# A change to a kernel

A Trainium2 kernel in raw Bass for eight cores. Each change is traced through the code before it is run; then its result is given, and at the end why.

## The inputs

From the reference program:

~~~python
kernel_name = 'mk_xattn_ffn_d1_seqx_r8_5d8995'
~~~

The reference program's inputs, by name, type and shape, before any split over the cores:

~~~text
x: float32 [64, 64, 128]
ctx_1024: float32 [64, 64, 128]
mask_1xSxS2_bf1: bool [1, 64, 64]
L0_xattn_w_q: float32 [128, 128]
L0_xattn_w_k: float32 [128, 128]
L0_xattn_w_v: float32 [128, 128]
L0_xattn_w_p: float32 [128, 128]
L0_xattn_w_o: float32 [128, 128]
L0_xattn_b_u: float32 [16, 8]
L0_xattn_b_v: float32 [16, 8]
L0_ffn_Wg: float32 [128, 8]
L0_ffn_bg: float32 [8]
L0_ffn_W1: float32 [8, 128, 128]
L0_ffn_b1: float32 [8, 128]
L0_ffn_W2: float32 [8, 128, 128]
L0_ffn_b2: float32 [8, 128]
~~~

## The kernel

This version passes the check below.

~~~python
from contextlib import ExitStack
import concourse.bass as bass
from concourse import mybir
F32 = mybir.dt.float32
BF16 = mybir.dt.bfloat16
U8 = mybir.dt.uint8
ALU = mybir.AluOpType
ACT = mybir.ActivationFunctionType
AX = mybir.AxisListType.X
CORES = 8
B, T, D = 64, 64, 128
H, DK = 16, 8
E = 8
NB = B // CORES
NT = NB * T // 128
NU = 2 * NT
HU = H // 2
W = HU * T
GROW = W + 1
PAIRS = H // 4
VU = W // 4 + 2 * DK
EPS = 1e-5
SCALE = float(DK) ** -0.5
NEG = 1e30
REFUSED = 2.0 ** 100
PARTS = 96
C_IDENT, C_HEAD, C_REACH, C_ORDER, C_PE, C_ONES, C_EXPERT, C_END = 0, 128, 136, 200, 208, 272, 336, 344
W_Q, W_V, W_P, W_BIAS, W_BG, W_END = 0, 128, 256, 512, 516, 524
PE_ORDER = [
    ("warm", 10), ("xT", 0), ("pos", 0), ("q", 0), ("k", 0), ("k", 1), ("G", 0), ("xT", 1), ("G", 1), ("q", 1),
    ("G", 2), ("G", 3), ("v", 0), ("G", 4), ("G", 5), ("S", 0), ("G", 6), ("G", 7), ("S", 1), ("S", 2), ("T", 0),
    ("S", 3), ("S", 4), ("T", 1), ("S", 5), ("PV", 0), ("T", 2), ("S", 6), ("T", 3), ("proj", 0), ("S", 7),
    ("PV", 1), ("T", 4), ("T", 5), ("x2T", 0), ("proj", 1), ("gate", 0), ("T", 6), ("PV", 2), ("bias", 0), ("U", 0),
    ("x2T", 1), ("proj", 2), ("gate", 1), ("T", 7), ("mask", 0), ("mask", 1), ("PV", 3), ("ohT", 0),
    ("bias", 1), ("U", 1), ("x2T", 2), ("gate", 2), ("proj", 3), ("mask", 2), ("mask", 3), ("Y", 0), ("Y", 1),
    ("bias", 2), ("U", 2), ("x2T", 3), ("gate", 3), ("ohT", 1), ("mask", 4), ("mask", 5), ("Y", 2), ("Y", 3),
    ("bias", 3), ("U", 3), ("ohT", 2), ("mask", 6), ("mask", 7), ("Y", 4), ("Y", 5), ("ohT", 3), ("Y", 6), ("Y", 7),
]
DVE_ORDER = [
    ("stats1", 0), ("ln1", 0), ("stats1", 1), ("pblk", 0), ("pblk", 1), ("ln1", 1), ("gm", 0), ("gm", 1),
    ("qu", 0), ("qu", 1), ("gm", 2), ("any", 0), ("gm", 3), ("qu", 2), ("gm", 4), ("gm", 5), ("qu", 3), ("add", 0),
    ("max", 0), ("gm", 6), ("gm", 7), ("add", 1), ("max", 1), ("add", 2), ("add", 3), ("max", 2), ("max", 3),
    ("add", 4), ("max", 4), ("add", 5), ("rden", 0), ("att", 0), ("max", 5), ("add", 6), ("x1", 0), ("max", 6),
    ("bn2", 0), ("aggr2", 0), ("vare2", 0), ("add", 7), ("ln2", 0), ("rden", 1), ("att", 1), ("max", 7), ("x1", 1),
    ("logit", 0), ("bn2", 1), ("top", 0), ("aggr2", 1), ("key", 0), ("vare2", 1), ("first", 0), ("neg", 0),
    ("ln2", 1), ("rden", 2), ("att", 2), ("oh", 0), ("logit", 1), ("top", 1), ("x1", 2), ("key", 1), ("bn2", 2),
    ("first", 1), ("aggr2", 2), ("neg", 1), ("vare2", 2), ("rden", 3), ("att", 3), ("ln2", 2), ("x1", 3),
    ("bn2", 3), ("logit", 2), ("aggr2", 3), ("top", 2), ("vare2", 3), ("key", 2), ("first", 2), ("neg", 2),
    ("ln2", 3), ("oh", 1), ("oh", 2), ("logit", 3), ("top", 3), ("key", 3), ("first", 3), ("neg", 3), ("oh", 3),
    ("y", 0), ("y", 1), ("y", 2), ("y", 3),
]
ACT_ORDER = [
    ("xTe", 0), ("qv", 0), ("qv", 1), ("xTe", 1), ("kblk", 0), ("kblk", 1), ("qv", 2), ("kblk", 2), ("qv", 3),
    ("kblk", 3), ("val", 0), ("kblk", 4), ("kblk", 5), ("kblk", 6), ("kblk", 7), ("exp", 0), ("pT", 0), ("exp", 1),
    ("pT", 1), ("exp", 2), ("exp", 3), ("pT", 2), ("exp", 4), ("pT", 3), ("exp", 5), ("pT", 4), ("exp", 6),
    ("x2e", 0), ("pT", 5), ("pT", 6), ("exp", 7), ("x2e", 1), ("pT", 7), ("gelu", 0), ("gelu", 1), ("ohe", 0),
    ("x2e", 2), ("gelu", 2), ("gelu", 3), ("x2e", 3), ("ohe", 1), ("gelu", 4), ("gelu", 5), ("ohe", 2),
    ("gelu", 6), ("gelu", 7), ("ohe", 3),
]
POOL_ORDER = [
    ("root1", 0), ("root1", 1), ("mask", 0), ("bias", 0), ("block", 0), ("sub", 0), ("sub", 1), ("sub", 2), ("sub", 3),
    ("sub", 4), ("sub", 5), ("root2", 0), ("sub", 6), ("sub", 7), ("root2", 1), ("root2", 2), ("root2", 3),
]
MISC_READ = {"x2T": "x2T", "gate": "logit", "ohT": "ohT"}
MISC = [item for item in PE_ORDER if item[0] in MISC_READ]
def xattn_moe_kernel(nc, x, kin, wts, cst, mask, b12_in, late, w1_in, w2_in, out):
    x_t = x.rearrange("(n p) d -> p n d", p=128)
    o_t = out.rearrange("(n p) d -> n p d", p=128)
    g_dram = nc.dram_tensor("shifted_rows", (NU, 128, GROW), F32, kind="Internal").ap()
    ctx = ExitStack()
    with ctx:
        def sb(name, shape, dt=F32):
            return ctx.enter_context(nc.sbuf_tensor(name, shape, dt))
        k_in = sb("k_in", [128, D + NB * T])
        wk = k_in[:, 0:D]
        ctxT = k_in[:, D:]
        wt = sb("wt", [128, W_END])
        wq, wv = wt[:, W_Q:W_V], wt[:, W_V:W_P]
        wp = wt[:, W_P:W_BIAS]
        b_uv = wt[:, W_BIAS:W_BG]
        bg_row = wt[:, W_BG:W_END]
        cs = sb("cs", [128, C_END])
        ident = cs[:, C_IDENT:C_HEAD]
        head_of = cs[:, C_HEAD:C_REACH]
        reach = cs[:, C_REACH:C_ORDER]
        order = cs[:, C_ORDER:C_PE]
        pe_rev = cs[:, C_PE:C_ONES]
        ones = cs[:, C_ONES:C_EXPERT].rearrange("p (hh c) -> p hh c", hh=2)
        expert = cs[0:PARTS, C_EXPERT:C_END]
        mask_u = sb("mask_u", [128, T], U8)
        b12 = sb("b12", [PARTS, 2 * D])
        lt = sb("lt", [128, D + E])
        wo, wg = lt[:, 0:D], lt[:, D:]
        w1 = sb("w1", [128, E * D])
        w2 = sb("w2", [128, E * D])
        x_in = sb("x_in", [128, NT, D])
        mask_f = sb("mask_f", [128, T])
        mask_neg = sb("mask_neg", [T, T], BF16)
        ident_h = sb("ident_h", [128, 128], BF16)
        query_of = sb("query_of", [T, 2, T], BF16)
        any_key = sb("any_key", [128, 4])
        part_hi = sb("part_hi", [PARTS, 2 * D], BF16)
        part_mid = sb("part_mid", [PARTS, 2 * D], BF16)
        rest_1 = sb("rest_1", [PARTS, 2 * D])
        rest_2 = sb("rest_2", [PARTS, 2 * D])
        b_parts = sb("b_parts", [PARTS, 2 * D], BF16)
        by_expert = sb("by_expert", [PARTS, E, 128], BF16)
        mhalf = sb("mhalf", [128, NT])
        stats = sb("stats", [128, NT, 6])
        mv = sb("mv", [128, NT, 2])
        vare = sb("vare", [128, NT])
        rstd = sb("rstd", [128, NT])
        xn = sb("xn", [128, NT, D])
        xT = sb("xT", [128, NB * T])
        qu = sb("qu", [128, 2, NT, 2, T])
        qv = sb("qv", [128, 2, NT, 2, T])
        kblk = sb("kblk", [128, 2, NT, HU, T])
        pblk = sb("pblk", [128, 2, HU, T])
        val = sb("val", [128, NB, 2 * VU])
        g_sb = sb("g_sb", [128, NU, GROW])
        bd = sb("bd", [128, NU, W])
        sc = sb("sc", [128, NU, HU, T])
        top_s = sb("top_s", [128, NU, HU])
        probT = sb("probT", [128, NU, 4, 128])
        rden = sb("rden", [128, NT, 128])
        attT = sb("attT", [128, NT, 128])
        x1 = sb("x1", [128, NT, D])
        stats2 = sb("stats2", [128, NT, 6])
        mv2 = sb("mv2", [128, NT, 2])
        vare2 = sb("vare2", [128, NT])
        rstd2 = sb("rstd2", [128, NT])
        xn2 = sb("xn2", [128, NT, D])
        x2T = sb("x2T", [128, NT, 128])
        logit = sb("logit", [128, NT, E])
        top = sb("top", [128, NT])
        key = sb("key", [128, NT, E])
        first = sb("first", [128, NT])
        onehot = sb("onehot", [128, NT, PARTS], BF16)
        ohT = sb("ohT", [PARTS, NT, 128], BF16)
        refused = sb("refused", [128, NT, E], BF16)
        hm = sb("hm", [128, NT, E, 128])
        y = sb("y", [128, NT, D])
        warm = sb("warm", [128, 128], BF16)
        warm_act = sb("warm_act", [128, 1])
        ps = ctx.enter_context(nc.psum_tensor("ps", [128, 8, 512], F32))
        score_ps = [ps[:, 0, :], ps[:, 1, :]]
        turn_ps = [ps[:, 2, :], ps[:, 3, :]]
        hid_ps = [[ps[:, c, :] for c in pair] for pair in ((4, 5), (2, 3))]
        y_ps = [ps[:, c, 0:128] for c in (0, 7)]
        misc_ps = ps[:, 6, :]
        tile_ps = [ps[:, c, :] for c in (7, 5, 7, 1)]
        pv_ps = [bank[:, 0:128] for bank in tile_ps]
        den_ps = [bank[:, 128:256] for bank in tile_ps]
        proj_ps = [bank[:, 256:256 + D] for bank in tile_ps]
        val_ps = ps[:, 0, :].rearrange("p (b pr d) -> p b pr d", b=NB, d=DK)
        k_ps = [ps[:, c, 0:256].rearrange("p (hh n j) -> p hh n j", hh=2, n=2) for c in (1, 5)]
        q_ps = [ps[:, c, 0:256].rearrange("p (hh n i) -> p hh n i", hh=2, n=2) for c in (4, 6)]
        xT_ps = [ps[:, c, 0:256] for c in (6, 7)]
        pos_ps = ps[:, 7, 0:2 * T].rearrange("p (hh c) -> p hh c", hh=2)
        warm_ps = ps[:, 3, :]
        names = """x_in0 x_in1 k_in wts cst mask_in b12_in late w1_in w2_in out
            warm zero_q zero_val zero_g zero_oh mhalf mask_f mask_neg query_of ident_h any
            part_hi rest_1 part_mid rest_2 b_parts by_expert
            stats mv vare rstd xn xT_ps xT k_ps kblk pos_ps pblk v_ps val q_ps qv qu
            G_ps gm S_ps sum_s top_s sub prob turned probT pv rden att proj x1 stats2 mv2 vare2 rstd2 xn2
            x2T_ps x2T gate logit top key first refused onehot ohT_ps ohT U hm Y y""".split()
        names += [f"{what}{u}" for what in ("g_out", "bd") for u in range(NU)]
        S = {n: ctx.enter_context(nc.semaphore("s_" + n)) for n in names}
        block = ctx.enter_context(nc.Block())
        @block.sync
        def _(sp):
            sp.dma_start(x_in[:, 0:2, :], x_t[:, 0:2, :]).then_inc(S["x_in0"], 16)
            sp.dma_start(cs[:], cst).then_inc(S["cst"], 16)
            sp.dma_start(x_in[:, 2:4, :], x_t[:, 2:4, :]).then_inc(S["x_in1"], 16)
            sp.dma_start(k_in[:], kin).then_inc(S["k_in"], 16)
            sp.dma_start(mask_u[:], mask).then_inc(S["mask_in"], 16)
            for dst, src, done in ((lt[:], late, "late"), (w1[:], w1_in, "w1_in"), (b12[:], b12_in, "b12_in"),
                                   (w2[:], w2_in, "w2_in")):
                sp.dma_start(dst, src).then_inc(S[done], 16)
            def g_store(units):
                first, last = units[0], units[-1] + 1
                sp.wait_ge(S["gm"], last)
                sp.wait_ge(S["zero_g"], 1)
                sp.dma_start(g_dram[first:last].rearrange("u p c -> p u c"), g_sb[:, first:last, :])\
                  .then_inc(S[f"g_out{first}"], 16)
            def g_shift(units):
                first, last = units[0], units[-1] + 1
                sp.wait_ge(S[f"g_out{first}"], 16)
                halves = g_dram[first:last].rearrange("u (bp i) c -> bp u (i c)", bp=2)[:, :, T - 1:T - 1 + T * (GROW - 1)]
                for bp in range(2):
                    sp.dma_start(bd[64 * bp:64 * bp + 64, first:last, :],
                                 halves[bp].rearrange("u (i c) -> i u c", c=GROW - 1)).then_inc(S[f"bd{first}"], 16)
            g_store([0])
            g_store([1])
            g_shift([0])
            g_store([2, 3])
            g_shift([1])
            for n in range(2, NT):
                g_store([2 * n, 2 * n + 1])
                g_shift([2 * n - 2, 2 * n - 1])
            g_shift([NU - 2, NU - 1])
            for n in range(NT):
                sp.wait_ge(S["y"], n + 1)
                sp.dma_start(o_t[n], y[:, n, :]).then_inc(S["out"], 16)
            sp.wait_ge(S["out"], 16 * NT)
        @block.gpsimd
        def _(pool):
            pool.memset(warm[:], 0.0).then_inc(S["warm"], 1)
            for blk in (qv, qu):
                pool.memset(blk[:], 0.0).then_inc(S["zero_q"], 1)
            pool.memset(mhalf[:], -0.5).then_inc(S["mhalf"], 1)
            pool.memset(g_sb[:, :, W:GROW], 0.0).then_inc(S["zero_g"], 1)
            pool.memset(onehot[:], 0.0).then_inc(S["zero_oh"], 1)
            for what, n in POOL_ORDER:
                if what == "root1":
                    pool.wait_ge(S["vare"], n + 1)
                    pool.wait_ge(S["mhalf"], 1)
                    two = slice(2 * n, 2 * n + 2)
                    pool.tensor_tensor(rstd[:, two], vare[:, two], mhalf[:, two], ALU.pow).then_inc(S["rstd"], 1)
                elif what == "mask":
                    pool.wait_ge(S["mask_in"], 16)
                    pool.tensor_copy(mask_f[:], mask_u[:]).then_inc(S["mask_f"], 1)
                    pool.wait_ge(S["mask_f"], 1)
                    pool.tensor_scalar(mask_neg[:], mask_f[0:T, :], 1.0, NEG, ALU.subtract, ALU.mult)\
                        .then_inc(S["mask_neg"], 1)
                    pool.wait_ge(S["cst"], 16)
                    for bp in range(2):
                        pool.tensor_copy(query_of[:, bp, :], ident[0:T, 0:T]).then_inc(S["query_of"], 1)
                    pool.wait_ge(S["query_of"], 2)
                    pool.tensor_copy(ident_h[:], ident).then_inc(S["ident_h"], 1)
                elif what == "bias":
                    pool.wait_ge(S["b12_in"], 16)
                    pool.tensor_copy(part_hi[:], b12[:]).then_inc(S["part_hi"], 1)
                    pool.wait_ge(S["part_hi"], 1)
                    pool.tensor_tensor(rest_1[:], b12[:], part_hi[:], ALU.subtract).then_inc(S["rest_1"], 1)
                    pool.wait_ge(S["rest_1"], 1)
                    pool.tensor_copy(part_mid[:], rest_1[:]).then_inc(S["part_mid"], 1)
                    pool.wait_ge(S["part_mid"], 1)
                    pool.tensor_tensor(rest_2[:], rest_1[:], part_mid[:], ALU.subtract).then_inc(S["rest_2"], 1)
                    pool.wait_ge(S["rest_2"], 1)
                    pool.tensor_copy(b_parts[:], rest_2[:]).then_inc(S["b_parts"], 1)
                    pool.wait_ge(S["b_parts"], 1)
                    pool.tensor_copy(b_parts[32:64, :], part_mid[32:64, :]).then_inc(S["b_parts"], 1)
                    pool.wait_ge(S["b_parts"], 2)
                    pool.tensor_copy(b_parts[0:32, :], part_hi[0:32, :]).then_inc(S["b_parts"], 1)
                    pool.wait_ge(S["b_parts"], 3)
                elif what == "block":
                    pool.wait_ge(S["cst"], 16)
                    pool.tensor_copy(by_expert[:], expert.unsqueeze(2).broadcast_to([PARTS, E, 128]))\
                        .then_inc(S["by_expert"], 1)
                elif what == "sub":
                    u = n
                    pool.wait_ge(S["top_s"], u + 1)
                    pool.wait_ge(S["sum_s"], u + 1)
                    pool.tensor_tensor(sc[:, u, :, :], sc[:, u, :, :],
                                       top_s[:, u, :].unsqueeze(2).broadcast_to([128, HU, T]), ALU.subtract)\
                        .then_inc(S["sub"], 1)
                elif what == "root2":
                    pool.wait_ge(S["vare2"], n + 1)
                    pool.tensor_tensor(rstd2[:, n:n + 1], vare2[:, n:n + 1], mhalf[:, n:n + 1], ALU.pow)\
                        .then_inc(S["rstd2"], 1)
        @block.scalar
        def _(act):
            act.dma_start(wt[:], wts).then_inc(S["wts"], 16)
            act.wait_ge(S["warm"], 1)
            act.activation(warm_act[:], warm[:, 0:1], ACT.Exp)
            for what, n in ACT_ORDER:
                u = n
                if what == "kblk":
                    half, n = divmod(n, HU // 2)
                    act.wait_ge(S["k_ps"], half + 1)
                    act.wait_ge(S["cst"], 16)
                    for v in (2 * n, 2 * n + 1):
                        act.activation(kblk[:, :, 2 * half:2 * half + 2, v, :], k_ps[half], ACT.Copy,
                                       scale=head_of[:, v:v + 1]).then_inc(S["kblk"], 1)
                elif what == "val":
                    act.wait_ge(S["v_ps"], n + 1)
                    act.wait_ge(S["zero_val"], 1)
                    of_pair = val[:].rearrange("p b (u c) -> p (b u) c", c=VU)[:, :, 0:W // 4]\
                        .rearrange("p bu (q c) -> p bu q c", q=PAIRS)
                    for h2 in range(2):
                        r = slice(64 * h2, 64 * h2 + 64)
                        act.activation(of_pair[r, :, :, h2 * DK:(h2 + 1) * DK],
                                       val_ps[r, :, :, :].rearrange("p b (u q) d -> p (b u) q d", u=2), ACT.Copy)\
                           .then_inc(S["val"], 1)
                elif what == "xTe":
                    act.wait_ge(S["xT_ps"], n + 1)
                    act.activation(xT[:, 256 * n:256 * n + 256], xT_ps[n], ACT.Copy).then_inc(S["xT"], 1)
                elif what == "qv":
                    h, hh = divmod(n, 2)
                    act.wait_ge(S["q_ps"], h + 1)
                    act.wait_ge(S["wts"], 16)
                    act.wait_ge(S["zero_q"], 1)
                    for bp in range(2):
                        r = slice(64 * bp, 64 * bp + 64)
                        act.activation(qv[r, hh, 2 * h:2 * h + 2, bp, :], q_ps[h][r, hh, :, :], ACT.Identity,
                                       bias=b_uv[r, 2 + hh:3 + hh]).then_inc(S["qv"], 1)
                elif what == "exp":
                    act.wait_ge(S["sub"], u + 1)
                    act.activation(sc[:, u, :, :], sc[:, u, :, :], ACT.Exp, scale=SCALE).then_inc(S["prob"], 1)
                elif what == "pT":
                    act.wait_ge(S["turned"], u + 1)
                    act.activation(probT[:, u, :, :], turn_ps[u % 2].rearrange("p (q t) -> p q t", q=4), ACT.Copy)\
                        .then_inc(S["probT"], 1)
                elif what == "x2e":
                    act.wait_ge(S["x2T_ps"], n + 1)
                    act.activation(x2T[:, n, :], misc_ps[:, 0:128], ACT.Copy).then_inc(S["x2T"], 1)
                elif what == "ohe":
                    act.wait_ge(S["ohT_ps"], n + 1)
                    act.activation(ohT[:, n, :], misc_ps[0:PARTS, 0:128], ACT.Copy).then_inc(S["ohT"], 1)
                elif what == "gelu":
                    t, half = divmod(n, 2)
                    act.wait_ge(S["U"], n + 1)
                    act.activation(hm[:, t, 4 * half:4 * half + 4, :].rearrange("p e t -> p (e t)"),
                                   hid_ps[t % 2][half], ACT.Gelu).then_inc(S["hm"], 1)
        @block.vector
        def _(dve):
            dve.memset(val[:], 0.0).then_inc(S["zero_val"], 1)
            for what, n in DVE_ORDER:
                u = n
                if what == "stats1":
                    dve.wait_ge(S[f"x_in{n}"], 16)
                    for t in (2 * n, 2 * n + 1):
                        dve.bn_stats(stats[:, t, :], x_in[:, t, :]).then_inc(S["stats"], 1)
                    for t in (2 * n, 2 * n + 1):
                        dve.wait_ge(S["stats"], t + 1)
                        dve.bn_aggr(mv[:, t, :], stats[:, t, :]).then_inc(S["mv"], 1)
                    dve.wait_ge(S["mv"], 2 * (n + 1))
                    two = slice(2 * n, 2 * n + 2)
                    dve.tensor_scalar(vare[:, two], mv[:, two, 1], EPS, None, ALU.add).then_inc(S["vare"], 1)
                elif what == "ln1":
                    dve.wait_ge(S["rstd"], n + 1)
                    for t in (2 * n, 2 * n + 1):
                        dve.tensor_scalar(xn[:, t, :], x_in[:, t, :], mv[:, t, 0:1], rstd[:, t:t + 1],
                                          ALU.subtract, ALU.mult).then_inc(S["xn"], 1)
                elif what == "pblk":
                    dve.wait_ge(S["pos_ps"], 1)
                    dve.tensor_tensor(pblk[:, n, :, :], pos_ps[:, n, :].unsqueeze(1).broadcast_to([128, HU, T]),
                                      head_of.unsqueeze(2).broadcast_to([128, HU, T]), ALU.mult).then_inc(S["pblk"], 1)
                elif what == "qu":
                    h, hh = divmod(n, 2)
                    dve.wait_ge(S["q_ps"], h + 1)
                    dve.wait_ge(S["qv"], 4 * (h + 1))
                    dve.wait_ge(S["wts"], 16)
                    dve.wait_ge(S["zero_q"], 2)
                    for bp in range(2):
                        r = slice(64 * bp, 64 * bp + 64)
                        dve.tensor_scalar(qu[r, hh, 2 * h:2 * h + 2, bp, :], q_ps[h][r, hh, :, :], b_uv[r, hh:hh + 1],
                                          None, ALU.add).then_inc(S["qu"], 1)
                elif what == "gm":
                    dve.wait_ge(S["G_ps"], u + 1)
                    dve.tensor_tensor(g_sb[:, u, 0:W].rearrange("p (h c) -> p h c", h=HU),
                                      turn_ps[u % 2].rearrange("p (h c) -> p h c", h=HU),
                                      reach.unsqueeze(1).broadcast_to([128, HU, T]), ALU.mult).then_inc(S["gm"], 1)
                elif what == "any":
                    dve.wait_ge(S["mask_f"], 1)
                    dve.tensor_reduce(any_key[:, 0:1], mask_f[:], AX, ALU.max).then_inc(S["any"], 1)
                    dve.wait_ge(S["any"], 1)
                    dve.reciprocal(any_key[:, 1:2], any_key[:, 0:1]).then_inc(S["any"], 1)
                    dve.wait_ge(S["any"], 2)
                    dve.tensor_tensor(any_key[:, 2:3], any_key[:, 0:1], any_key[:, 1:2], ALU.mult).then_inc(S["any"], 1)
                elif what == "add":
                    dve.wait_ge(S["S_ps"], u + 1)
                    dve.wait_ge(S[f"bd{u if u < 2 else u // 2 * 2}"], 32)
                    dve.tensor_tensor(sc[:, u, :, :].rearrange("p h j -> p (h j)"), score_ps[u % 2],
                                      bd[:, u, :], ALU.add).then_inc(S["sum_s"], 1)
                elif what == "max":
                    dve.wait_ge(S["sum_s"], u + 1)
                    dve.tensor_reduce(top_s[:, u, :], sc[:, u, :, :], AX, ALU.max).then_inc(S["top_s"], 1)
                elif what == "rden":
                    dve.wait_ge(S["pv"], n + 1)
                    dve.reciprocal(rden[:, n, :], den_ps[n]).then_inc(S["rden"], 1)
                elif what == "att":
                    dve.wait_ge(S["rden"], n + 1)
                    dve.tensor_tensor(attT[:, n, :], pv_ps[n], rden[:, n, :], ALU.mult).then_inc(S["att"], 1)
                elif what == "x1":
                    dve.wait_ge(S["proj"], n + 1)
                    dve.wait_ge(S["any"], 3)
                    dve.scalar_tensor_tensor(x1[:, n, :], proj_ps[n], any_key[:, 2:3], x_in[:, n, :], ALU.mult, ALU.add)\
                       .then_inc(S["x1"], 1)
                elif what == "bn2":
                    dve.wait_ge(S["x1"], n + 1)
                    dve.bn_stats(stats2[:, n, :], x1[:, n, :]).then_inc(S["stats2"], 1)
                elif what == "aggr2":
                    dve.wait_ge(S["stats2"], n + 1)
                    dve.bn_aggr(mv2[:, n, :], stats2[:, n, :]).then_inc(S["mv2"], 1)
                elif what == "vare2":
                    dve.wait_ge(S["mv2"], n + 1)
                    dve.tensor_scalar(vare2[:, n:n + 1], mv2[:, n, 1:2], EPS, None, ALU.add).then_inc(S["vare2"], 1)
                elif what == "ln2":
                    dve.wait_ge(S["rstd2"], n + 1)
                    dve.tensor_scalar(xn2[:, n, :], x1[:, n, :], mv2[:, n, 0:1], rstd2[:, n:n + 1],
                                      ALU.subtract, ALU.mult).then_inc(S["xn2"], 1)
                elif what == "logit":
                    dve.wait_ge(S["gate"], n + 1)
                    dve.tensor_tensor(logit[:, n, :], misc_ps[:, 0:E], bg_row, ALU.add).then_inc(S["logit"], 1)
                elif what == "top":
                    dve.wait_ge(S["logit"], n + 1)
                    dve.tensor_reduce(top[:, n:n + 1], logit[:, n, :], AX, ALU.max).then_inc(S["top"], 1)
                elif what == "key":
                    dve.wait_ge(S["top"], n + 1)
                    dve.scalar_tensor_tensor(key[:, n, :], logit[:, n, :], top[:, n:n + 1], order,
                                             ALU.is_equal, ALU.mult).then_inc(S["key"], 1)
                elif what == "first":
                    dve.wait_ge(S["key"], n + 1)
                    dve.tensor_reduce(first[:, n:n + 1], key[:, n, :], AX, ALU.max).then_inc(S["first"], 1)
                elif what == "neg":
                    dve.wait_ge(S["first"], n + 1)
                    dve.tensor_scalar(refused[:, n, :], key[:, n, :], first[:, n:n + 1], -REFUSED,
                                      ALU.not_equal, ALU.mult).then_inc(S["refused"], 1)
                elif what == "oh":
                    dve.wait_ge(S["first"], n + 1)
                    dve.wait_ge(S["zero_oh"], 1)
                    dve.tensor_scalar(onehot[:, n, :].rearrange("p (part e) -> p part e", part=3)[:, :, 0:E],
                                      key[:, n, :].unsqueeze(1).broadcast_to([128, 3, E]), first[:, n:n + 1], None,
                                      ALU.is_equal)\
                       .then_inc(S["onehot"], 1)
                elif what == "y":
                    dve.wait_ge(S["Y"], 2 * (n + 1))
                    dve.tensor_tensor(y[:, n, :], y_ps[n % 2], x1[:, n, :], ALU.add).then_inc(S["y"], 1)
        @block.tensor
        def _(pe):
            pe.wait_ge(S["warm"], 1)
            for what, n in PE_ORDER:
                u = n
                if what in MISC_READ:
                    m = MISC.index((what, n))
                    if m:
                        before, t = MISC[m - 1]
                        pe.wait_ge(S[MISC_READ[before]], t + 1)
                    else:
                        pe.wait_ge(S["qv"], 8)
                        pe.wait_ge(S["qu"], 8)
                if what == "warm":
                    for _ in range(n):
                        pe.matmul(warm_ps, warm[:], warm[:].unsqueeze(1).broadcast_to([128, 4, 128]), start=True, stop=True)
                elif what == "k":
                    pe.wait_ge(S["k_in"], 16)
                    of_parity = ctxT.rearrange("p (n bp j) -> p n bp j", n=NT, bp=2)
                    for hh in range(2):
                        for bp in range(2):
                            last = pe.matmul(k_ps[n][64 * bp:64 * bp + 64, hh, :, :], wk[:, 64 * hh:64 * hh + 64],
                                             of_parity[:, 2 * n:2 * n + 2, bp, :], start=True, stop=True)
                    last.then_inc(S["k_ps"], 1)
                elif what == "pos":
                    pe.wait_ge(S["wts"], 16)
                    pe.wait_ge(S["cst"], 16)
                    for hh in range(2):
                        last = pe.matmul(pos_ps[:, hh, :], wp[:, 128 * hh:128 * hh + 128], pe_rev, start=True, stop=True)
                    last.then_inc(S["pos_ps"], 1)
                elif what == "v":
                    pe.wait_ge(S["k_in"], 16)
                    pe.wait_ge(S["wts"], 16)
                    for b in range(NB):
                        for h2 in range(2):
                            last = pe.matmul(val_ps[64 * h2:64 * h2 + 64, b, :, :], ctxT[:, b * T:(b + 1) * T],
                                             wv.rearrange("k (pr h2 d) -> k pr h2 d", h2=2, d=DK)[:, :, h2, :],
                                             start=True, stop=True)
                    last.then_inc(S["v_ps"], 1)
                elif what == "xT":
                    pe.wait_ge(S["xn"], 2 * (n + 1))
                    pe.wait_ge(S["cst"], 16)
                    if n:
                        pe.wait_ge(S["pblk"], 2)
                    for t in range(2):
                        last = pe.transpose(xT_ps[n][:, 128 * t:128 * t + 128], xn[:, 2 * n + t, :], ident)
                    last.then_inc(S["xT_ps"], 1)
                elif what == "q":
                    pe.wait_ge(S["wts"], 16)
                    pe.wait_ge(S["xT"], n + 1)
                    if n:
                        pe.wait_ge(S["xT"], 1)
                    of_parity = xT[:].rearrange("p (n bp i) -> p n bp i", n=NT, bp=2)
                    for hh in range(2):
                        for bp in range(2):
                            last = pe.matmul(q_ps[n][64 * bp:64 * bp + 64, hh, :, :], wq[:, 64 * hh:64 * hh + 64],
                                             of_parity[:, 2 * n:2 * n + 2, bp, :], start=True, stop=True)
                    last.then_inc(S["q_ps"], 1)
                elif what == "G":
                    t, hh = divmod(u, 2)
                    pe.wait_ge(S["qv"], 4 * (t // 2) + 2 * (hh + 1))
                    pe.wait_ge(S["pblk"], hh + 1)
                    if u >= 2:
                        pe.wait_ge(S["gm"], u - 1)
                    pe.matmul(turn_ps[u % 2], qv[:, hh, t, :, :].rearrange("p b i -> p (b i)"),
                              pblk[:, hh, :, :].rearrange("p h c -> p (h c)"), start=True, stop=True)\
                      .then_inc(S["G_ps"], 1)
                elif what == "S":
                    t, hh = divmod(u, 2)
                    pe.wait_ge(S["qu"], 4 * (t // 2) + 2 * (hh + 1))
                    pe.wait_ge(S["kblk"], HU * (t // 2 + 1))
                    if u == 0:
                        pe.wait_ge(S["val"], 2)
                    if u == 1:
                        pe.wait_ge(S["kblk"], HU)
                    if u >= 2:
                        pe.wait_ge(S["sum_s"], u - 1)
                    pe.matmul(score_ps[u % 2], qu[:, hh, t, :, :].rearrange("p b i -> p (b i)"),
                              kblk[:, hh, t, :, :].rearrange("p h j -> p (h j)"), start=True, stop=False)
                    pe.wait_ge(S["mask_neg"], 1)
                    pe.wait_ge(S["query_of"], 2)
                    pe.matmul(score_ps[u % 2], query_of[:].rearrange("q b i -> q (b i)"),
                              mask_neg[:].unsqueeze(1).broadcast_to([T, HU, T]), start=False, stop=True)\
                      .then_inc(S["S_ps"], 1)
                elif what == "T":
                    pe.wait_ge(S["prob"], u + 1)
                    if u < 2:
                        pe.wait_ge(S["gm"], NU)
                    else:
                        pe.wait_ge(S["probT"], u - 1)
                    flat = sc[:, u, :, :].rearrange("p h j -> p (h j)")
                    for q in range(4):
                        last = pe.transpose(turn_ps[u % 2][:, 128 * q:128 * q + 128], flat[:, 128 * q:128 * q + 128], ident)
                    last.then_inc(S["turned"], 1)
                elif what == "PV":
                    pe.wait_ge(S["probT"], 2 * (n + 1))
                    pe.wait_ge(S["val"], 2)
                    if n == 0:
                        pe.wait_ge(S["xT"], 2)
                    elif n == 1:
                        pe.wait_ge(S["kblk"], 2 * HU)
                    elif n == 2:
                        pe.wait_ge(S["x1"], 1)
                    else:
                        pe.wait_ge(S["sum_s"], NU)
                    rows = [slice(32 * q, 32 * q + 32) for q in range(PAIRS)]
                    for hh in range(2):
                        for q in range(PAIRS):
                            pe.matmul(den_ps[n][rows[q], :], ones[:, hh, :], probT[:, 2 * n + hh, q, :],
                                      start=(hh == 0), stop=(hh == 1))
                    for bp in range(2):
                        for hh in range(2):
                            for q in range(PAIRS):
                                at = hh * (W // 4) + 32 * q
                                last = pe.matmul(pv_ps[n][rows[q], 64 * bp:64 * bp + 64], val[:, 2 * n + bp, at:at + 32],
                                                 probT[:, 2 * n + hh, q, 64 * bp:64 * bp + 64],
                                                 start=(hh == 0), stop=(hh == 1))
                    last.then_inc(S["pv"], 1)
                elif what == "proj":
                    pe.wait_ge(S["att"], n + 1)
                    pe.wait_ge(S["late"], 16)
                    pe.matmul(proj_ps[n], attT[:, n, :], wo, start=True, stop=True).then_inc(S["proj"], 1)
                elif what == "x2T":
                    pe.wait_ge(S["xn2"], n + 1)
                    pe.transpose(misc_ps[:, 0:128], xn2[:, n, :], ident).then_inc(S["x2T_ps"], 1)
                elif what == "gate":
                    pe.wait_ge(S["x2T"], n + 1)
                    pe.matmul(misc_ps[:, 0:E], x2T[:, n, :], wg, start=True, stop=True).then_inc(S["gate"], 1)
                elif what == "ohT":
                    pe.wait_ge(S["onehot"], n + 1)
                    pe.wait_ge(S["ident_h"], 1)
                    pe.matmul(misc_ps[0:PARTS, 0:128], onehot[:, n, :], ident_h[:], start=True, stop=True)\
                      .then_inc(S["ohT_ps"], 1)
                elif what == "bias":
                    pe.wait_ge(S["b_parts"], 3)
                    pe.wait_ge(S["by_expert"], 1)
                    if n == 0:
                        pe.wait_ge(S["qv"], 4)
                        pe.wait_ge(S["qu"], 4)
                        pe.wait_ge(S["x1"], 2)
                    elif n == 1:
                        pe.wait_ge(S["probT"], NU)
                    else:
                        pe.wait_ge(S["hm"], 2 * (n - 1))
                    for half in range(2):
                        pe.matmul(hid_ps[n % 2][half], b_parts[:, 0:D],
                                  by_expert[:, 4 * half:4 * half + 4, :].rearrange("p e t -> p (e t)"),
                                  start=True, stop=False, skip_group_check=True)
                elif what == "U":
                    pe.wait_ge(S["w1_in"], 16)
                    pe.wait_ge(S["x2T"], n + 1)
                    for e in range(E):
                        pe.matmul(hid_ps[n % 2][e // 4][:, 128 * (e % 4):128 * (e % 4) + 128],
                                  w1[:, e * D:(e + 1) * D], x2T[:, n, :], start=False, stop=False, skip_group_check=True)
                elif what == "mask":
                    t, half = divmod(u, 2)
                    pe.wait_ge(S["refused"], t + 1)
                    pe.wait_ge(S["ident_h"], 1)
                    for e in range(4):
                        at = 4 * half + e
                        last = pe.matmul(hid_ps[t % 2][half][:, 128 * e:128 * e + 128],
                                         refused[:, t, at:at + 1].broadcast_to([128, 128]), ident_h[:],
                                         start=False, stop=True, skip_group_check=True)
                    last.then_inc(S["U"], 1)
                elif what == "Y":
                    t, half = divmod(u, 2)
                    pe.wait_ge(S["w2_in"], 16)
                    if half == 0 and t >= 2:
                        pe.wait_ge(S["y"], t - 1)
                    elif half == 0 and t == 1:
                        pe.wait_ge(S["x1"], 3)
                    elif half == 0:
                        pe.wait_ge(S["sum_s"], NU - 1)
                    pe.wait_ge(S["hm"], u + 1)
                    for e in range(4 * half, 4 * half + 4):
                        last = pe.matmul(y_ps[t % 2], hm[:, t, e, :], w2[:, e * D:(e + 1) * D], start=(e == 0), stop=False)
                    if half:
                        pe.wait_ge(S["ohT"], t + 1)
                        last = pe.matmul(y_ps[t % 2], ohT[:, t, :], b_parts[:, D:2 * D], start=False, stop=True)
                    last.then_inc(S["Y"], 1)
def constants():
    import numpy as np
    p = np.arange(128)
    cst = np.zeros((128, C_END), np.float32)
    cst[:, C_IDENT:C_HEAD] = np.eye(128)
    cst[p, C_HEAD + p // DK % HU] = 1.0
    cst[:, C_REACH:C_ORDER] = np.arange(T)[None, :] >= T - 1 - p[:, None] % T
    cst[:, C_ORDER:C_PE] = E - np.arange(E)
    cst[:, C_EXPERT:C_END] = p[:, None] % (PARTS // 3) == np.arange(E)[None, :]
    theta = np.arange(T, dtype=np.float32)[:, None] / np.float32(10000.0) ** (
        np.arange(0, D, 2, dtype=np.float32) / np.float32(D))
    enc = np.stack([np.sin(theta), np.cos(theta)], axis=-1).reshape(T, D)
    cst[:, C_PE:C_ONES] = enc[::-1].T
    for h2 in range(2):
        for hh in range(2):
            at = C_ONES + 32 * hh + 2 * DK * hh + DK * h2
            cst[64 * h2:64 * h2 + 64, at:at + DK] = 1
    return cst
def kernel(x, ctx_1024, mask_1xSxS2_bf1, L0_xattn_w_q, L0_xattn_w_k, L0_xattn_w_v, L0_xattn_w_p, L0_xattn_w_o,
           L0_xattn_b_u, L0_xattn_b_v, L0_ffn_Wg, L0_ffn_bg, L0_ffn_W1, L0_ffn_b1, L0_ffn_W2, L0_ffn_b2):
    import numpy as np
    import concourse.bacc as bacc
    from concourse.bass_utils import run_bass_kernel_spmd
    f = lambda a: np.asarray(a)
    halves = lambda a: np.tile(f(a).reshape(2, HU * DK).T, (2, 1))
    wp2 = np.tile(f(L0_xattn_w_p).reshape(D, 2, 1, HU * DK), (1, 1, 2, 1)).reshape(D, 2 * 128)
    wo_rows = f(L0_xattn_w_o).reshape(2, PAIRS, 2 * DK, D).transpose(1, 0, 2, 3).reshape(D, D)
    b12 = np.zeros((3, PARTS // 3, 2 * D), np.float32)
    b12[:, 0:E, :] = np.concatenate([f(L0_ffn_b1), f(L0_ffn_b2)], axis=1)
    b12 = b12.reshape(PARTS, 2 * D)
    mask = np.tile(f(mask_1xSxS2_bf1)[0].view(np.uint8), (2, 1))
    same = {
        "wts": np.concatenate([f(L0_xattn_w_q), f(L0_xattn_w_v), wp2, halves(L0_xattn_b_u), halves(L0_xattn_b_v),
                               np.tile(f(L0_ffn_bg)[None, :], (128, 1))], axis=1),
        "cst": constants(),
        "mask": mask,
        "b12": b12,
        "late": np.concatenate([wo_rows, f(L0_ffn_Wg)], axis=1),
        "w1": f(L0_ffn_W1).transpose(1, 0, 2).reshape(D, E * D),
        "w2": f(L0_ffn_W2).transpose(1, 0, 2).reshape(D, E * D),
    }
    xs = f(x).reshape(CORES, NB * T, D)
    cs = f(ctx_1024).reshape(CORES, NB * T, D)
    maps = []
    for c in range(CORES):
        own = {"x": xs[c], "kin": np.concatenate([f(L0_xattn_w_k), cs[c].T], axis=1)}
        maps.append({"in_" + name: np.ascontiguousarray(a) for name, a in (own | same).items()})
    nc = bacc.Bacc("TRN2", target_bir_lowering=False, num_devices=CORES)
    args = [nc.dram_tensor("in_" + name, maps[0]["in_" + name].shape, mybir.dt.from_np(maps[0]["in_" + name].dtype),
                           kind="ExternalInput").ap()
            for name in ("x", "kin", "wts", "cst", "mask", "b12", "late", "w1", "w2")]
    args.append(nc.dram_tensor("out", (NB * T, D), F32, kind="ExternalOutput").ap())
    xattn_moe_kernel(nc, *args)
    r = run_bass_kernel_spmd(nc, maps, core_ids=list(range(CORES)))
    return np.concatenate([r.results[c]["out"] for c in range(CORES)], axis=0).reshape(B, T, D)
~~~

## The check

Each version is built for the chip and then run in the instruction-level simulator with its race detector on. The run must end, and the outputs must be finite and agree with the reference within bounds. A version can fail by a data race, a semaphore race, a deadlock, NaN or inf, wrong values, a read of memory that it has not written, or a refusal by the build. The simulator fills memory that was never written with NaN and refuses most reads of bytes that still belong to an earlier tile. The race detector takes semaphore waits and drains, with what follows from them, as order. Queue order serves between TensorE's matmuls and transposes, except in the row-tile case below; on another engine it does not order a compute instruction's write after an earlier compute instruction's read, whatever the distance. It also counts as data races, when nothing orders them, two engines on one PSUM bank and 32-partition quadrant, reads included; two matmuls from different row tiles of one tiling mode into one bank and quadrant; and two Pool instructions in which different Q7 cores both read or both write the same 16 partitions, the cores being counted from each operand's start partition. A wait on an engine's compute instruction covers its earlier compute instructions. Most reads of SBUF or PSUM bytes last written under another tensor's name are refused, padding included.

## Change 1, to the kernel above

~~~diff
--- before.py
+++ after.py
@@ -24,17 +24,18 @@
 NEG = 1e30
 REFUSED = 2.0 ** 100
 PARTS = 96
-C_IDENT, C_HEAD, C_REACH, C_ORDER, C_PE, C_ONES, C_EXPERT, C_END = 0, 128, 136, 200, 208, 272, 336, 344
+ROWS = 128
+C_IDENT, C_HEAD, C_REACH, C_ORDER, C_PE, C_ONES, C_OTHERS, C_END = 0, 128, 136, 200, 208, 272, 336, 344
 W_Q, W_V, W_P, W_BIAS, W_BG, W_END = 0, 128, 256, 512, 516, 524
 PE_ORDER = [
     ("warm", 10), ("xT", 0), ("pos", 0), ("q", 0), ("k", 0), ("k", 1), ("G", 0), ("xT", 1), ("G", 1), ("q", 1),
     ("G", 2), ("G", 3), ("v", 0), ("G", 4), ("G", 5), ("S", 0), ("G", 6), ("G", 7), ("S", 1), ("S", 2), ("T", 0),
     ("S", 3), ("S", 4), ("T", 1), ("S", 5), ("PV", 0), ("T", 2), ("S", 6), ("T", 3), ("proj", 0), ("S", 7),
-    ("PV", 1), ("T", 4), ("T", 5), ("x2T", 0), ("proj", 1), ("gate", 0), ("T", 6), ("PV", 2), ("bias", 0), ("U", 0),
-    ("x2T", 1), ("proj", 2), ("gate", 1), ("T", 7), ("mask", 0), ("mask", 1), ("PV", 3), ("ohT", 0),
-    ("bias", 1), ("U", 1), ("x2T", 2), ("gate", 2), ("proj", 3), ("mask", 2), ("mask", 3), ("Y", 0), ("Y", 1),
-    ("bias", 2), ("U", 2), ("x2T", 3), ("gate", 3), ("ohT", 1), ("mask", 4), ("mask", 5), ("Y", 2), ("Y", 3),
-    ("bias", 3), ("U", 3), ("ohT", 2), ("mask", 6), ("mask", 7), ("Y", 4), ("Y", 5), ("ohT", 3), ("Y", 6), ("Y", 7),
+    ("PV", 1), ("T", 4), ("T", 5), ("x2T", 0), ("proj", 1), ("gate", 0), ("T", 6), ("PV", 2), ("U", 0),
+    ("T", 7), ("x2T", 1), ("proj", 2), ("gate", 1), ("ohT", 0), ("PV", 3), ("U", 1), ("mask", 0), ("mask", 1),
+    ("x2T", 2), ("proj", 3), ("gate", 2), ("ohT", 1), ("mask", 2), ("mask", 3), ("Y", 0), ("Y", 1),
+    ("U", 2), ("x2T", 3), ("gate", 3), ("ohT", 2), ("mask", 4), ("mask", 5), ("Y", 2), ("Y", 3),
+    ("U", 3), ("ohT", 3), ("mask", 6), ("mask", 7), ("Y", 4), ("Y", 5), ("Y", 6), ("Y", 7),
 ]
 DVE_ORDER = [
     ("stats1", 0), ("ln1", 0), ("stats1", 1), ("pblk", 0), ("pblk", 1), ("ln1", 1), ("gm", 0), ("gm", 1),
@@ -42,20 +43,20 @@
     ("max", 0), ("gm", 6), ("gm", 7), ("add", 1), ("max", 1), ("add", 2), ("add", 3), ("max", 2), ("max", 3),
     ("add", 4), ("max", 4), ("add", 5), ("rden", 0), ("att", 0), ("max", 5), ("add", 6), ("x1", 0), ("max", 6),
     ("bn2", 0), ("aggr2", 0), ("vare2", 0), ("add", 7), ("ln2", 0), ("rden", 1), ("att", 1), ("max", 7), ("x1", 1),
-    ("logit", 0), ("bn2", 1), ("top", 0), ("aggr2", 1), ("key", 0), ("vare2", 1), ("first", 0), ("neg", 0),
-    ("ln2", 1), ("rden", 2), ("att", 2), ("oh", 0), ("logit", 1), ("top", 1), ("x1", 2), ("key", 1), ("bn2", 2),
-    ("first", 1), ("aggr2", 2), ("neg", 1), ("vare2", 2), ("rden", 3), ("att", 3), ("ln2", 2), ("x1", 3),
-    ("bn2", 3), ("logit", 2), ("aggr2", 3), ("top", 2), ("vare2", 3), ("key", 2), ("first", 2), ("neg", 2),
-    ("ln2", 3), ("oh", 1), ("oh", 2), ("logit", 3), ("top", 3), ("key", 3), ("first", 3), ("neg", 3), ("oh", 3),
+    ("logit", 0), ("bn2", 1), ("top", 0), ("aggr2", 1), ("key", 0), ("vare2", 1), ("first", 0), ("oh", 0),
+    ("ln2", 1), ("rden", 2), ("att", 2), ("logit", 1), ("x1", 2), ("top", 1), ("bn2", 2), ("key", 1),
+    ("aggr2", 2), ("first", 1), ("vare2", 2), ("oh", 1), ("rden", 3), ("att", 3), ("ln2", 2), ("x1", 3),
+    ("bn2", 3), ("logit", 2), ("aggr2", 3), ("top", 2), ("vare2", 3), ("key", 2), ("first", 2), ("oh", 2),
+    ("ln2", 3), ("logit", 3), ("top", 3), ("key", 3), ("first", 3), ("oh", 3),
     ("y", 0), ("y", 1), ("y", 2), ("y", 3),
 ]
 ACT_ORDER = [
     ("xTe", 0), ("qv", 0), ("qv", 1), ("xTe", 1), ("kblk", 0), ("kblk", 1), ("qv", 2), ("kblk", 2), ("qv", 3),
     ("kblk", 3), ("val", 0), ("kblk", 4), ("kblk", 5), ("kblk", 6), ("kblk", 7), ("exp", 0), ("pT", 0), ("exp", 1),
     ("pT", 1), ("exp", 2), ("exp", 3), ("pT", 2), ("exp", 4), ("pT", 3), ("exp", 5), ("pT", 4), ("exp", 6),
-    ("x2e", 0), ("pT", 5), ("pT", 6), ("exp", 7), ("x2e", 1), ("pT", 7), ("gelu", 0), ("gelu", 1), ("ohe", 0),
-    ("x2e", 2), ("gelu", 2), ("gelu", 3), ("x2e", 3), ("ohe", 1), ("gelu", 4), ("gelu", 5), ("ohe", 2),
-    ("gelu", 6), ("gelu", 7), ("ohe", 3),
+    ("x2e", 0), ("pT", 5), ("pT", 6), ("exp", 7), ("x2e", 1), ("pT", 7), ("ohe", 0), ("gelu", 0), ("gelu", 1),
+    ("x2e", 2), ("ohe", 1), ("gelu", 2), ("gelu", 3), ("x2e", 3), ("ohe", 2), ("gelu", 4), ("gelu", 5), ("ohe", 3),
+    ("gelu", 6), ("gelu", 7),
 ]
 POOL_ORDER = [
     ("root1", 0), ("root1", 1), ("mask", 0), ("bias", 0), ("block", 0), ("sub", 0), ("sub", 1), ("sub", 2), ("sub", 3),
@@ -85,8 +86,8 @@
         reach = cs[:, C_REACH:C_ORDER]
         order = cs[:, C_ORDER:C_PE]
         pe_rev = cs[:, C_PE:C_ONES]
-        ones = cs[:, C_ONES:C_EXPERT].rearrange("p (hh c) -> p hh c", hh=2)
-        expert = cs[0:PARTS, C_EXPERT:C_END]
+        ones = cs[:, C_ONES:C_OTHERS].rearrange("p (hh c) -> p hh c", hh=2)
+        others = cs[PARTS:ROWS, C_OTHERS:C_END]
         mask_u = sb("mask_u", [128, T], U8)
         b12 = sb("b12", [PARTS, 2 * D])
         lt = sb("lt", [128, D + E])
@@ -104,7 +105,7 @@
         rest_1 = sb("rest_1", [PARTS, 2 * D])
         rest_2 = sb("rest_2", [PARTS, 2 * D])
         b_parts = sb("b_parts", [PARTS, 2 * D], BF16)
-        by_expert = sb("by_expert", [PARTS, E, 128], BF16)
+        pick = sb("pick", [ROWS, E, 128], BF16)
         mhalf = sb("mhalf", [128, NT])
         stats = sb("stats", [128, NT, 6])
         mv = sb("mv", [128, NT, 2])
@@ -135,9 +136,8 @@
         top = sb("top", [128, NT])
         key = sb("key", [128, NT, E])
         first = sb("first", [128, NT])
-        onehot = sb("onehot", [128, NT, PARTS], BF16)
-        ohT = sb("ohT", [PARTS, NT, 128], BF16)
-        refused = sb("refused", [128, NT, E], BF16)
+        onehot = sb("onehot", [128, NT, ROWS], BF16)
+        ohT = sb("ohT", [ROWS, NT, 128], BF16)
         hm = sb("hm", [128, NT, E, 128])
         y = sb("y", [128, NT, D])
         warm = sb("warm", [128, 128], BF16)
@@ -160,10 +160,10 @@
         warm_ps = ps[:, 3, :]
         names = """x_in0 x_in1 k_in wts cst mask_in b12_in late w1_in w2_in out
             warm zero_q zero_val zero_g zero_oh mhalf mask_f mask_neg query_of ident_h any
-            part_hi rest_1 part_mid rest_2 b_parts by_expert
+            part_hi rest_1 part_mid rest_2 b_parts pick
             stats mv vare rstd xn xT_ps xT k_ps kblk pos_ps pblk v_ps val q_ps qv qu
             G_ps gm S_ps sum_s top_s sub prob turned probT pv rden att proj x1 stats2 mv2 vare2 rstd2 xn2
-            x2T_ps x2T gate logit top key first refused onehot ohT_ps ohT U hm Y y""".split()
+            x2T_ps x2T gate logit top key first onehot ohT_ps ohT U hm Y y""".split()
         names += [f"{what}{u}" for what in ("g_out", "bd") for u in range(NU)]
         S = {n: ctx.enter_context(nc.semaphore("s_" + n)) for n in names}
         block = ctx.enter_context(nc.Block())
@@ -246,8 +246,11 @@
                     pool.wait_ge(S["b_parts"], 3)
                 elif what == "block":
                     pool.wait_ge(S["cst"], 16)
-                    pool.tensor_copy(by_expert[:], expert.unsqueeze(2).broadcast_to([PARTS, E, 128]))\
-                        .then_inc(S["by_expert"], 1)
+                    pool.tensor_scalar(pick[PARTS:ROWS, :, :], others.unsqueeze(2).broadcast_to([ROWS - PARTS, E, 128]),
+                                       -REFUSED, None, ALU.mult).then_inc(S["pick"], 1)
+                    pool.wait_ge(S["pick"], 1)
+                    pool.tensor_copy(pick[0:PARTS, :, :], b_parts[:, 0:D].unsqueeze(1).broadcast_to([PARTS, E, 128]))\
+                        .then_inc(S["pick"], 1)
                 elif what == "sub":
                     u = n
                     pool.wait_ge(S["top_s"], u + 1)
@@ -307,7 +310,7 @@
                     act.activation(x2T[:, n, :], misc_ps[:, 0:128], ACT.Copy).then_inc(S["x2T"], 1)
                 elif what == "ohe":
                     act.wait_ge(S["ohT_ps"], n + 1)
-                    act.activation(ohT[:, n, :], misc_ps[0:PARTS, 0:128], ACT.Copy).then_inc(S["ohT"], 1)
+                    act.activation(ohT[:, n, :], misc_ps[:, 0:128], ACT.Copy).then_inc(S["ohT"], 1)
                 elif what == "gelu":
                     t, half = divmod(n, 2)
                     act.wait_ge(S["U"], n + 1)
@@ -404,15 +407,11 @@
                 elif what == "first":
                     dve.wait_ge(S["key"], n + 1)
                     dve.tensor_reduce(first[:, n:n + 1], key[:, n, :], AX, ALU.max).then_inc(S["first"], 1)
-                elif what == "neg":
-                    dve.wait_ge(S["first"], n + 1)
-                    dve.tensor_scalar(refused[:, n, :], key[:, n, :], first[:, n:n + 1], -REFUSED,
-                                      ALU.not_equal, ALU.mult).then_inc(S["refused"], 1)
                 elif what == "oh":
                     dve.wait_ge(S["first"], n + 1)
                     dve.wait_ge(S["zero_oh"], 1)
-                    dve.tensor_scalar(onehot[:, n, :].rearrange("p (part e) -> p part e", part=3)[:, :, 0:E],
-                                      key[:, n, :].unsqueeze(1).broadcast_to([128, 3, E]), first[:, n:n + 1], None,
+                    dve.tensor_scalar(onehot[:, n, :].rearrange("p (part e) -> p part e", part=4)[:, :, 0:E],
+                                      key[:, n, :].unsqueeze(1).broadcast_to([128, 4, E]), first[:, n:n + 1], None,
                                       ALU.is_equal)\
                        .then_inc(S["onehot"], 1)
                 elif what == "y":
@@ -549,11 +548,11 @@
                 elif what == "ohT":
                     pe.wait_ge(S["onehot"], n + 1)
                     pe.wait_ge(S["ident_h"], 1)
-                    pe.matmul(misc_ps[0:PARTS, 0:128], onehot[:, n, :], ident_h[:], start=True, stop=True)\
+                    pe.matmul(misc_ps[:, 0:128], onehot[:, n, :], ident_h[:], start=True, stop=True)\
                       .then_inc(S["ohT_ps"], 1)
-                elif what == "bias":
-                    pe.wait_ge(S["b_parts"], 3)
-                    pe.wait_ge(S["by_expert"], 1)
+                elif what == "U":
+                    pe.wait_ge(S["w1_in"], 16)
+                    pe.wait_ge(S["x2T"], n + 1)
                     if n == 0:
                         pe.wait_ge(S["qv"], 4)
                         pe.wait_ge(S["qu"], 4)
@@ -562,24 +561,17 @@
                         pe.wait_ge(S["probT"], NU)
                     else:
                         pe.wait_ge(S["hm"], 2 * (n - 1))
-                    for half in range(2):
-                        pe.matmul(hid_ps[n % 2][half], b_parts[:, 0:D],
-                                  by_expert[:, 4 * half:4 * half + 4, :].rearrange("p e t -> p (e t)"),
-                                  start=True, stop=False, skip_group_check=True)
-                elif what == "U":
-                    pe.wait_ge(S["w1_in"], 16)
-                    pe.wait_ge(S["x2T"], n + 1)
                     for e in range(E):
                         pe.matmul(hid_ps[n % 2][e // 4][:, 128 * (e % 4):128 * (e % 4) + 128],
-                                  w1[:, e * D:(e + 1) * D], x2T[:, n, :], start=False, stop=False, skip_group_check=True)
+                                  w1[:, e * D:(e + 1) * D], x2T[:, n, :], start=(e % 4 == 0), stop=False,
+                                  skip_group_check=True)
                 elif what == "mask":
                     t, half = divmod(u, 2)
-                    pe.wait_ge(S["refused"], t + 1)
-                    pe.wait_ge(S["ident_h"], 1)
+                    pe.wait_ge(S["ohT"], t + 1)
+                    pe.wait_ge(S["pick"], 2)
                     for e in range(4):
-                        at = 4 * half + e
                         last = pe.matmul(hid_ps[t % 2][half][:, 128 * e:128 * e + 128],
-                                         refused[:, t, at:at + 1].broadcast_to([128, 128]), ident_h[:],
+                                         pick[:, 4 * half + e, :], ohT[:, t, :],
                                          start=False, stop=True, skip_group_check=True)
                     last.then_inc(S["U"], 1)
                 elif what == "Y":
@@ -595,8 +587,7 @@
                     for e in range(4 * half, 4 * half + 4):
                         last = pe.matmul(y_ps[t % 2], hm[:, t, e, :], w2[:, e * D:(e + 1) * D], start=(e == 0), stop=False)
                     if half:
-                        pe.wait_ge(S["ohT"], t + 1)
-                        last = pe.matmul(y_ps[t % 2], ohT[:, t, :], b_parts[:, D:2 * D], start=False, stop=True)
+                        last = pe.matmul(y_ps[t % 2], ohT[0:PARTS, t, :], b_parts[:, D:2 * D], start=False, stop=True)
                     last.then_inc(S["Y"], 1)
 def constants():
     import numpy as np
@@ -606,7 +597,7 @@
     cst[p, C_HEAD + p // DK % HU] = 1.0
     cst[:, C_REACH:C_ORDER] = np.arange(T)[None, :] >= T - 1 - p[:, None] % T
     cst[:, C_ORDER:C_PE] = E - np.arange(E)
-    cst[:, C_EXPERT:C_END] = p[:, None] % (PARTS // 3) == np.arange(E)[None, :]
+    cst[PARTS:PARTS + E, C_OTHERS:C_END] = np.arange(E)[:, None] != np.arange(E)[None, :]
     theta = np.arange(T, dtype=np.float32)[:, None] / np.float32(10000.0) ** (
         np.arange(0, D, 2, dtype=np.float32) / np.float32(D))
     enc = np.stack([np.sin(theta), np.cos(theta)], axis=-1).reshape(T, D)
~~~

### Trace

1. The diff, hunk by hunk.
 - Constants: `ROWS = 128`; columns 336:344 of `cst` become C_OTHERS.
 - PE_ORDER: every `bias` item goes; U, ohT, mask and T 7 move.
 - DVE_ORDER: every `neg` goes; `oh` follows `first`. ACT_ORDER: each `ohe` moves ahead of its gelus.
 - Views: `others = cs[96:128, 336:344]`.
 - Buffers: `pick` [128, 8, 128] bf16 replaces `by_expert`; `onehot` and `ohT` widen to 128; `refused` goes.
 - Semaphores: `pick` replaces `by_expert`; `refused` goes.
 - Pool `block`: two writes of `pick`. ACT `ohe`: 128 partitions of bank 6. DVE `oh`: four parts.
 - PE: ohT has M=128; U takes the bank waits and start flags; mask multiplies `pick` by `ohT`; Y reads `ohT[0:PARTS]` without an ohT wait.
 - Host: rows 96..103 of the table hold `e' != e`.

2. Values of the mask matmul. For expert e the output is the sum over k of `pick[k,e,d]*ohT[k,tok]`. Rows k = 32*part + e' below 96 hold the three bf16 parts of b1[e'], independent of e. `ohT` is 1 at k = 32*part + c for chosen expert c, so b1[c] is added to all eight blocks. Row 96+c adds -2^100 where c != e, and zero where c == e. Rows 104..127 hold -0 against zero. Block c is therefore U + b1[c]; the others are near -2^100, as the old masking made them, and gelu takes them to zero. Does one token ever have two chosen experts? `order` is 8 down to 1 and `first` is the maximum key, so equality marks one expert. The layout [d, tok] matches U, whose lhsT is w1 and whose rhs is x2T.

3. `onehot` split: 128 = 4 x 32, and `[:, :, 0:E]` writes columns 0..7, 32..39, 64..71 and 96..103. The Pool memset covers the whole widened tensor and `oh` waits `zero_oh`, so ohT reads no unwritten byte. `misc_ps[:, 0:128]` is fully written by the M=128 matmul before `ohe` copies 128 partitions.

4. Pool `block`. Operands are SBUF, the start partition is 96 with 32 rows, and the output is bf16, in which -2^100 is exact. `others` lies inside `cs`, covered by `cst` >= 16. Cores are counted from the start, so core 0 reads cs 96..111, which core 6 read in the `ident_h` copy. Is there an order between them? `bias` comes between, and its waits up to `pool.wait_ge(S["b_parts"], 3)` are on later Pool instructions, which cover the earlier copy. The Trainium skill says that Pool order alone is no barrier between cores. After it, `pool.wait_ge(S["pick"], 1)` stands before the copy into rows 0:96, which starts at 0 like the following `sub`. Input `b_parts[:, 0:D]` is complete at count 3. Both parts cover all 128 rows of `pick`.

5. Removed waits. `bias` carried `b_parts` >= 3 for PE, and Y still reads `b_parts[:, D:2*D]`. Mask waits `pick` >= 2, which Pool reaches only after its own wait on `b_parts` 3; mask 0 precedes Y 0. Y's dropped wait on ohT t+1 is made by mask(2t): mask 0 before Y 1, mask 2 before Y 3, mask 4 before Y 5, mask 6 before Y 7. The `ident_h` wait remains in ohT, the only remaining reader.

6. PSUM accumulation in U. With e=0 and e=4, start=True clears the written bits of the two hid banks; e=1,2,3 have start=False into columns 128, 256, 384. Could they add to old scores or transposes? The Trainium skill's PSUM page says that `first_mm` clears the bits of the whole 2 KiB bank on the written quadrants, and that clear bits mean overwrite. M=128 spans all quadrants, and each start is the first matmul in its bank. Mask then accumulates with no other start between: U 1 starts only in banks 2 and 3, while U 0 is open in 4 and 5. `skip_group_check=True` stands on all of them. Both mask operands are bf16; K is 128 throughout, so no differing row tiles arise.

7. Bank reuse. U 0 (banks 4, 5): `qv` >= 4 and `qu` >= 4 close q_ps[0]; `x1` >= 2 closes tile 1 in bank 5. U 1 (banks 2, 3): `probT` >= 8, with T 7 now earlier on PE. U 2: `hm` >= 2, the gelus of tile 0. U 3: `hm` >= 4. Banks 0, 1 and 7 keep their waits in PV and Y.

8. Bank 6. MISC becomes x2T0, gate0, x2T1, gate1, ohT0, x2T2, gate2, ohT1, x2T3, gate3, ohT2, ohT3. Each waits for its predecessor's reader: ohT0 on `logit` >= 2, x2T2 on `ohT` >= 1, x2T3 on `ohT` >= 2, ohT3 on `ohT` >= 3. ACT and DVE reads of the bank are thus ordered through PE.

9. Could the new orders deadlock? First trip: U 0 needs x2T 1 (x2e 0, after exp 6) and x1 2; proj 1 is earlier. T 7 needs exp 7 and probT 6, both before x2e 1 on ACT. x2T1 needs ln2 1, whose root2 1 follows sub 7 and max 7. proj 2 needs att 2, which DVE places before logit 1; gate1 follows.
 Middle: ohT0 needs logit 2 and onehot 1, both earlier on DVE than rden 3, so PV 3 issues. mask 0,1 need ohe 0, after pT 7. x2T2 needs ln2 2, after att 3, satisfied by PV 3. proj 3 then feeds x1 3, before logit 2. x2e 2 stands behind gelu 0,1, whose masks precede x2T2. ohT1 needs logit 3 and onehot 2. mask 2,3 need ohe 1, right after x2e 2.
 Last: x2T3 needs ln2 3, which DVE reaches before logit 3; x2e 3 stands behind gelu 2,3, fed by mask 2,3. ohT2 needs logit 4 and onehot 3. ohe 2 precedes mask 4,5; U 3 takes `hm` >= 4. ohT3 needs onehot 4; ohe 3 comes after gelu 4,5, whose masks are done. Y 4 needs y 1, which DVE issues after oh 3 and which needs only Y 2. No cycle appears.

10. Semaphores and leftovers. `pick` is raised only by two Pool instructions, the second after a wait at 1, so 2 is unambiguous. `U` is raised by masks 0..7 in order, matching gelu n+1. No printed line still names `expert`, `refused`, `by_expert` or C_EXPERT. DVE's `oh` directly after `first` carries its wait, so the same-engine read is ordered. SBUF growth is a few hundred bytes per partition.

11. Weighing. No fault was found. The riskiest access is the Pool write of `pick[96:128]` reading cs with shifted cores, closed by `pool.wait_ge(S["b_parts"], 3)`; next is U's partial-bank start, closed by the whole-bank clearing. The forecast is a pass, with a remaining doubt about a builder rule on the new operands.

Verdict before the run: it passes the check (chance of passing: 90 in 100).

### Result

The version passed the check. It also gave the right result on a Trainium2 chip.

## Why change 1 passed

A near version failed with a data race:

~~~text
RaceCondition: Serialization hazard (Pool instruction with Q7 core 0 reading SBUF partitions 96-111 then Pool instruction with Q7 core 6 reading SBUF partitions 96-111): the earlier instruction is Pool instruction #26 and engine Pool is only synchronized with Pool instructions through #25 when the current instruction issues; two Q7 cores both reading, or both writing, the same 16 SBUF partitions at the same time can corrupt data and hang the Pool engine (seen on trn2 hardware). Make the Pool engine wait for the earlier instruction's completion before it issues the current one.
Earlier instruction:
[cut]
~~~

From that version to this one:

~~~diff
--- before.py
+++ after.py
@@ -249,4 +249,5 @@
                     pool.tensor_scalar(pick[PARTS:ROWS, :, :], others.unsqueeze(2).broadcast_to([ROWS - PARTS, E, 128]),
                                        -REFUSED, None, ALU.mult).then_inc(S["pick"], 1)
+                    pool.wait_ge(S["pick"], 1)
                     pool.tensor_copy(pick[0:PARTS, :, :], b_parts[:, 0:D].unsqueeze(1).broadcast_to([PARTS, E, 128]))\
                         .then_inc(S["pick"], 1)
~~~

The place most easily broken is Pool's new write of `pick[PARTS:ROWS, :, :]`. Its operands start at partition 96, and the check counts cores from each operand's start, so core 0 reads `cs` rows 96-111. Pool queue order does not separate the Q7 cores, as the skill's GPSIMD page states; for two cores reading the same 16 partitions the message asks for a wait on the earlier instruction's completion.

The near version lacks only `pool.wait_ge(S["pick"], 1)`. Its message has core 0 reading 96-111, then core 6 reading 96-111, with Pool synchronized only through #25. The earlier instruction is the `tensor_scalar`, the only Pool instruction with operands that start at partition 96 and the first after the wait on `b_parts` 3. The later is cut. It is not the next `tensor_copy`, which touches rows 0-95 with cores 0-5; by the code it is `sub` 0, the next Pool instruction after that copy, whose 128-row read gives core 6 rows 96-111. `sub` waits only for `top_s` and `sum_s`, which do not follow from `pick`. The added wait finishes the `tensor_scalar` first.

On the earlier side, `pool.wait_ge(S["b_parts"], 3)` orders the `ident_h` copy, where core 6 read those rows. The new U start flags hold because `first_mm` clears the whole bank's bits on all four quadrants before e=1..3 write.

The trace in hindsight. The forecast was right. Step 4 decided it: it has the core shift and quotes both waits.

Step 11 is false in "closed by `pool.wait_ge(S["b_parts"], 3)`": that line orders only the earlier Pool instructions, the `ident_h` copy among them. The later side needs `pool.wait_ge(S["pick"], 1)`, and the near run fails without it.

Step 10 is false in "`oh` directly after `first`": for tile 1 `("vare2", 2)` stands between them; it is direct for tiles 0, 2 and 3. The wait on `first` orders all four.

Step 1 is incomplete: PE also swaps `("gate", 2)` and `("proj", 3)`, and DVE moves `("x1", 2)`, `("bn2", 2)` and `("aggr2", 2)` ahead of `top`, `key` and `first` of tile 1.

The pass settles step 11's doubt about a builder rule on the new operands and, for the simulator, step 9's deadlock question. The chip run gave the right result.

To carry over. When a Pool instruction gets operands starting at a partition other than 0, count its cores from that start and look for a semaphore wait against the earlier and the later Pool instructions on the same 16-partition groups, beyond the immediate neighbour.
